# A change to a kernel

A Trainium2 kernel in raw Bass for eight cores. Each change is traced through the code before it is run; then its result is given, and at the end why.

## The inputs

From the reference program:

~~~python
kernel_name = 'mk_seq_preln_d1_jaxref_2048_d084f5'
def setup_inputs(seed: int = 0):
    np.random.seed(seed)
    _w = jnp.asarray
    def _L0_attn_setup():
        import jax, jax.numpy as jnp
        import numpy as np
        N_KV_HEAD = 8
        GROUP_SIZE = 4
        ROPE_BASE = 10000.0
        def _rope(x):
            t, d = (x.shape[-2], x.shape[-1])
            j = jnp.arange(d // 2, dtype=jnp.float32)
            theta = jnp.asarray(ROPE_BASE, jnp.float32) ** (-2.0 * j / d)
            pos = (jnp.arange(t, dtype=jnp.float32) + 1.0)[:, None]
            ang = pos * theta[None, :]
            C = jnp.concatenate([ang, ang], axis=-1)
            x2 = jnp.concatenate([-x[..., d // 2:], x[..., :d // 2]], axis=-1)
            return x * jnp.cos(C) + x2 * jnp.sin(C)
        key = jax.random.key(seed)
        ks = jax.random.split(key, 9)
        b, t, e = (2, 2048, 2048)
        kv = e // GROUP_SIZE
        s_in = 1.0 / np.sqrt(e)
        return {'x': jax.random.normal(ks[0], (b, t, e), jnp.float32), 'Wq': jax.random.normal(ks[1], (e, e), jnp.float32) * s_in, 'bq': jax.random.normal(ks[2], (e,), jnp.float32) * 0.01, 'Wk': jax.random.normal(ks[3], (kv, e), jnp.float32) * s_in, 'bk': jax.random.normal(ks[4], (kv,), jnp.float32) * 0.01, 'Wv': jax.random.normal(ks[5], (kv, e), jnp.float32) * s_in, 'bv': jax.random.normal(ks[6], (kv,), jnp.float32) * 0.01, 'Wo': jax.random.normal(ks[7], (e, e), jnp.float32) * s_in, 'bo': jax.random.normal(ks[8], (e,), jnp.float32) * 0.01}
    _L0_attn_in = _L0_attn_setup()
    def _L0_ffn_setup():
        import jax, jax.numpy as jnp
        import numpy as np
        D_HIDDEN = 2048
        D_EXPERT = 1408
        N_EXPERTS = 8
        TOP_K = 2
        N_SHARED = 2
        D_SHARED = D_EXPERT * N_SHARED
        key = jax.random.key(seed)
        ks = jax.random.split(key, 8)
        s = 0.02
        return {'x': jax.random.normal(ks[0], (4, 2048, D_HIDDEN), dtype=jnp.float32), 'W_g': jax.random.normal(ks[1], (D_HIDDEN, N_EXPERTS), dtype=jnp.float32) * s, 'Wg': jax.random.normal(ks[2], (N_EXPERTS, D_HIDDEN, D_EXPERT), dtype=jnp.float32) * s, 'Wu': jax.random.normal(ks[3], (N_EXPERTS, D_HIDDEN, D_EXPERT), dtype=jnp.float32) * s, 'Wd': jax.random.normal(ks[4], (N_EXPERTS, D_EXPERT, D_HIDDEN), dtype=jnp.float32) * s, 'Ws_gate': jax.random.normal(ks[5], (D_HIDDEN, D_SHARED), dtype=jnp.float32) * s, 'Ws_up': jax.random.normal(ks[6], (D_HIDDEN, D_SHARED), dtype=jnp.float32) * s, 'Ws_down': jax.random.normal(ks[7], (D_SHARED, D_HIDDEN), dtype=jnp.float32) * s}
    _L0_ffn_in = _L0_ffn_setup()
    _d = {
        "L0_attn_x": _L0_attn_in["x"],
        "L0_attn_Wq": _L0_attn_in["Wq"],
        "L0_attn_bq": _L0_attn_in["bq"],
        "L0_attn_Wk": _L0_attn_in["Wk"],
        "L0_attn_bk": _L0_attn_in["bk"],
        "L0_attn_Wv": _L0_attn_in["Wv"],
        "L0_attn_bv": _L0_attn_in["bv"],
        "L0_attn_Wo": _L0_attn_in["Wo"],
        "L0_attn_bo": _L0_attn_in["bo"],
        "L0_ffn_W_g": _L0_ffn_in["W_g"],
        "L0_ffn_Wg": _L0_ffn_in["Wg"],
        "L0_ffn_Wu": _L0_ffn_in["Wu"],
        "L0_ffn_Wd": _L0_ffn_in["Wd"],
        "L0_ffn_Ws_gate": _L0_ffn_in["Ws_gate"],
        "L0_ffn_Ws_up": _L0_ffn_in["Ws_up"],
        "L0_ffn_Ws_down": _L0_ffn_in["Ws_down"],
    }
    _x0 = _d["L0_attn_x"]
    _d["L0_attn_x"] = jax.random.normal(jax.random.fold_in(jax.random.key(seed), 1), (4, 2048, 2048), dtype=_x0.dtype)
    del _x0
    return _d
~~~

## The kernel

This version passes the check below. Parts that the changes do not touch are left out, as marked.

~~~python
import numpy as np
import ml_dtypes
import concourse.bass as bass
import concourse.mybir as mybir
from concourse.bass_utils import run_bass_kernel_spmd
F32 = mybir.dt.float32
BF16 = mybir.dt.bfloat16
I32 = mybir.dt.int32
AF = mybir.ActivationFunctionType
OP = mybir.AluOpType
AX = mybir.AxisListType
B, T, E = 4, 2048, 2048
H, G, D = 8, 4, 64
NQ = 1024
NEXP = 8
HID = 1408
NCH = 11
FT = 16
EPS = 1e-5
NEG = -30000.0
S0 = 384
SD = 256
ND = 6
OV0 = NEXP * S0
NSLOT = OV0 + ND * SD
# ... lines 26 to 32 stand in the diff
    def view(self, off, p0, p1, cols, dtype):
        return self.h[p0:p1, off:off + cols * mybir.dt.size(dtype)].bitcast(dtype)
def share(n, parts, k):
    return range(n * k // parts, n * (k + 1) // parts)
def build_program():
    nc = bass.Bass("TRN2", target_bir_lowering=False)
    pe, dve, act, pool, sp = nc.tensor, nc.vector, nc.scalar, nc.gpsimd, nc.sync
    def inp(name, shape, dt=F32):
        return nc.dram_tensor(name, shape, dt, kind="ExternalInput")
    dx = inp("x_tm", [T, E]).ap()
    dWk = inp("Wk_s", [4, 128, 2048]).ap()
    dWv = inp("Wv_s", [4, 128, 2048]).ap()
    dWq = inp("Wq_s", [4, 4, 128, 2048]).ap()
    dWo = inp("Wo_s", [4, 4, 128, 2048]).ap()
    hWg_r = inp("W_g", [E, NEXP])
    dSGU = inp("shared_gu", [2, NCH, 2, 128, E]).ap()
# ... lines 49 to 55 stand in the diff
    dmaskS = inp("maskS", [128, 256], BF16).ap()
    dmaskT = inp("maskT", [128, 512], BF16).ap()
    dconst = inp("consts", [128, 512]).ap()
    dout = nc.dram_tensor("out_tm", [NQ, E], F32, kind="ExternalOutput").ap()
    dx2 = nc.dram_tensor("x2s", [NQ, E], F32).ap()
    dxn2 = nc.dram_tensor("xn2s", [NQ, E], BF16).ap()
# ... lines 62 to 70 stand in the diff
        s = cm.__enter__()
        cms.append(cm)
        return s
    arena_cm = nc.sbuf_tensor("arena", [128, 207 * 1024], mybir.dt.uint8)
    M = Mem(arena_cm.__enter__())
    psum_cm = nc.psum_tensor("psum", [128, 4096], F32)
    psum = psum_cm.__enter__()
    def PS(bank, c0=0, c1=512, p0=0, p1=128):
        return psum[p0:p1, bank * 512 + c0:bank * 512 + c1]
    def PB(bank, c0=0, c1=1024, p0=0, p1=128):
        return psum[p0:p1, bank * 512 + c0 // 2:bank * 512 + c1 // 2].bitcast(BF16)
    O_K, O_V, R_Q, R_W, R_P, R_L = 6144, 38912, 55552, 88320, 153856, 186624
    I128b = M.view(0, 0, 128, 128, BF16)
# ... lines 84 to 102 left out
    rstd = [M.view(4432 + 4 * r, 0, 128, 1, F32) for r in range(4)]
    mp = [M.view(4448 + 64 * r, 0, 128, 16, F32).rearrange("p (g c) -> p g c", c=4) for r in range(3)]
    mneg = [M.view(4640 + 16 * r, 0, 128, 4, F32) for r in range(2)]
    mparts = [M.view(4704 + 16 * r, 0, 128, 8, BF16).rearrange("p (g c) -> p g c", c=2) for r in range(2)]
    rz = [M.view(4736 + 16 * r, 0, 128, 4, F32) for r in range(2)]
    st2 = M.view(4768, 0, 128, 24, F32)
    mv2 = M.view(4864, 0, 128, 2, F32)
    lnv2 = M.view(4872, 0, 128, 1, F32)
    rstd2 = M.view(4876, 0, 128, 1, F32)
    w1 = M.view(4880, 0, 128, 8, F32)
    w2 = M.view(4912, 0, 128, 8, F32)
    slot1 = M.view(4944, 0, 128, 8, I32)
# ... lines 115 to 123 stand in the diff
    nc.const_aps.register(F32, 0.0, fc[:, 0:1])
    nc.const_aps.register(F32, EPS, fc[:, 1:2])
    def load_act_set(idx):
        act.add_instruction(mybir.InstLoadActFuncSet(
            name=nc.get_next_instruction_name(), act_func_set_id=idx, ins=[], outs=[]))
    nc.all_engine_barrier()
    x_in = [M.view(R_Q + 8192 * r, 0, 128, E, F32) for r in range(3)]
    xT_odd = [M.view(R_Q + 24576 + 4096 * r, 0, 128, E, BF16) for r in range(2)]
    Wk = M.view(R_W, 0, 128, 8192, BF16)
    Wv = M.view(R_W + 16384, 0, 128, 8192, BF16)
    xT_own = [M.view(R_W + 32768 + 4096 * p, 0, 128, E, BF16) for p in range(8)]
    Wq = [M.view(o, 0, 128, 8192, BF16) for o in (R_P, R_P + 16384, R_W, R_W + 16384)]
    xn = [M.view(R_L + 4096 * r, 0, 128, E, BF16) for r in range(2)]
    tab_own = M.view(R_L + 8192, 0, 128, 1024, F32)
    tab = [M.view(R_L + 12288 + 512 * r, 0, 128, 128, F32) for r in range(3)]
    t1 = M.view(R_L + 13824, 0, 128, 512, F32)
# ... lines 140 to 155 stand in the diff
    s_tabo = sem("own_tables_loaded")
    s_wk = [sem(f"wk_loaded{r}") for r in range(4)]
    s_wv = sem("wv_loaded")
    s_wq = [sem(f"wq_loaded{r}") for r in range(4)]
    s_mv = sem("moments_done")
    s_rstd = sem("rstd_done")
    s_xn = sem("x_normed")
    s_xt = sem("x_turned")
    s_xe = sem("x_turned_copied")
    s_k = sem("k_product_done")
    s_kf = sem("k_product_read")
    s_kr = sem("k_rotated")
    s_kt = sem("k_turned")
    s_ke = sem("k_turned_copied")
    s_v = sem("v_product_done")
    s_ve = sem("v_copied")
    s_q = sem("q_product_done")
    s_qf = sem("q_product_read")
# ... lines 174 to 194 stand in the diff
                sp.wait_ge(s_xn, t - 2)
                sp.dma_start(out=x_in[t % 3], in_=dx[t * 128:(t + 1) * 128, :]).then_inc(s_x[t % 3], 16)
# ... lines 197 to 227 stand in the diff
        for j in range(18):
            if j < 16:
                act.wait_ge(s_mv, j + 1)
                act.activation(out=lnv[j % 4], in_=mv[j % 4][:, 1:2], func=AF.Ln, bias=EPS)
                act.drain()
                act.activation(out=rstd[j % 4], in_=lnv[j % 4], func=AF.Exp, scale=-0.5).then_inc(s_rstd, 1)
            if 1 <= j < 17:
                t = j - 1
                act.wait_ge(s_xt, t + 1)
                if t % 2 == 1 and t >= 5:
                    act.wait_ge(s_v, t - 3)
                act.copy(out=xT(t), in_=psum[:, (t % 2) * 1024:(t % 2) * 1024 + 1024].bitcast(BF16)).then_inc(s_xe, 1)
# ... lines 240 to 242 left out
                act.copy(out=va[:, t, :, 0:64], in_=PS(5).rearrange("p (h d) -> p h d", d=64)).then_inc(s_ve, 1)
                act.wait_ge(s_kt, t + 1)
                act.copy(out=kT[0:64, :, t * 128:(t + 1) * 128],
                         in_=PB(7, 0, 1024, 0, 64).rearrange("p (h t) -> p h t", t=128)).then_inc(s_ke, 1)
    def rope(ps, tb, out):
        p3 = ps.rearrange("p (h d) -> p h d", d=64)
        a3 = t1.rearrange("p (h d) -> p h d", d=64)
        b3 = t2.rearrange("p (h d) -> p h d", d=64)
        dve.tensor_tensor(out=a3, in0=p3, in1=tb[:, 0:64].unsqueeze(1).to_broadcast([128, 8, 64]), op=OP.mult)
        dve.tensor_tensor(out=b3[:, :, 0:32], in0=p3[:, :, 32:64],
                          in1=tb[:, 64:96].unsqueeze(1).to_broadcast([128, 8, 32]), op=OP.mult)
        return dve.tensor_tensor(out=b3[:, :, 32:64], in0=p3[:, :, 0:32],
# ... lines 255 to 260 stand in the diff
                dve.wait_ge(s_rstd, t + 1)
                if t >= 2:
                    dve.wait_ge(s_xt, t - 1)
                dve.tensor_scalar(out=xn[t % 2], in0=x_in[t % 3], scalar1=mv[t % 4][:, 0:1],
                                  scalar2=rstd[t % 4], op0=OP.subtract, op1=OP.mult).then_inc(s_xn, 1)
            if j < 16:
                dve.wait_ge(s_x[j % 3], 16 * (j // 3 + 1))
                for i in range(4):
# ... lines 269 to 279 stand in the diff
                dve.wait_ge(s_k, t + 1)
                rope(PS(4 + 2 * (t % 2)), tab[t % 3], kr).then_inc(s_kf, 1)
                dve.drain()
                if t >= 1:
                    dve.wait_ge(s_kt, t)
                dve.tensor_tensor(out=kr, in0=t1, in1=t2, op=OP.add).then_inc(s_kr, 1)
        dve.wait_ge(s_tabo, 16)
        for c in range(4):
            for p in range(8):
                n = c * 8 + p
                dve.wait_ge(s_q, n + 1)
                dve.drain()
# ... lines 292 to 295 left out
    def one_pe():
# ... lines 297 to 302 left out
                                 xn[t % 2][:, f * 128:(f + 1) * 128], I128b)
            m.then_inc(s_xt, 1)
        pe.wait_ge(s_const, 16)
        turn(0)
        for t in range(16):
            bank = 4 + 2 * (t % 2)
            pe.wait_ge(s_xe, t + 1)
            if t >= 2:
                pe.wait_ge(s_kf, t - 1)
            for f in range(FT):
                if t == 0 and f % 4 == 0:
                    pe.wait_ge(s_wk[f // 4], 16)
                pe.matmul(PS(bank), xT(t)[:, f * 128:(f + 1) * 128], Wk[:, f * 512:(f + 1) * 512],
                          start=(f == 0), stop=False)
            if t == 0:
                pe.wait_ge(s_brow, 16)
            pe.matmul(PS(bank), ones128[0:2, :], brow[:, 0:512], start=False, stop=True).then_inc(s_k, 1)
            if t < 15:
                turn(t + 1)
            if t == 0:
                pe.wait_ge(s_wv, 64)
            else:
                pe.wait_ge(s_ve, t)
            for f in range(FT):
                pe.matmul(PS(5), xT(t)[:, f * 128:(f + 1) * 128], Wv[:, f * 512:(f + 1) * 512],
                          start=(f == 0), stop=False)
            pe.matmul(PS(5), ones128[0:2, :], brow[:, 512:1024], start=False, stop=True).then_inc(s_v, 1)
            pe.wait_ge(s_kr, t + 1)
            if t >= 1:
                pe.wait_ge(s_ke, t)
# ... lines 333 to 338 stand in the diff
                n = c * 8 + p
                if n >= 4:
                    pe.wait_ge(s_qf, n - 3)
                elif n == 0:
                    pe.wait_ge(s_xe, 16)
                for f in range(FT):
                    pe.matmul(PS(n % 4), xT_own[p][:, f * 128:(f + 1) * 128], Wq[c][:, f * 512:(f + 1) * 512],
                              start=(f == 0), stop=False)
                pe.matmul(PS(n % 4), ones128[0:2, :], brow[:, 1024 + c * 512:1536 + c * 512],
                          start=False, stop=True).then_inc(s_q, 1)
    one_sync()
    one_pool()
    one_act()
    one_dve()
    one_pe()
    Wo = [M.view(R_W + 16384 * c, 0, 128, 8192, BF16) for c in range(4)]
    PT = [M.view(R_P + 1024 * r, 0, 128, 512, BF16) for r in range(16)]
    y = [M.view(R_P + 16384 + 4096 * r, 0, 128, E, BF16) for r in range(2)]
    yT = M.view(R_P + 24576, 0, 128, E, BF16)
# ... lines 358 to 363 stand in the diff
    PAIR = [7 - s // 8 for s in range(NSTEP)]
    NT = [2 * (PAIR[s] + 1) for s in range(NSTEP)]
    NS = [2 if NT[s] == 2 else 4 * ((NT[s] + 3) // 4) for s in range(NSTEP)]
    TILE0, ITEM0 = [0], [0]
    for s in range(NSTEP):
        TILE0.append(TILE0[-1] + NT[s])
        ITEM0.append(ITEM0[-1] + NS[s])
    NTILE = TILE0[-1]
    LAG = 6
    P_YT, P_WO, P_XT, P_LG, P_END = (0, 11), (22, 42, 62, 82), (123, 134), 145, 161
    P_RSTD, P_NORM = 106, 110
    POST0 = [TILE0[8 * (j + 1)] + LAG + 1 for j in range(8)]
    def post_units(m):
        for j in range(7):
# ... lines 378 to 384 stand in the diff
    s_qt = sem("q_turned")
    s_qe = sem("q_turned_copied")
    s_S = sem("scores_done")
    s_red = sem("scores_reduced")
    s_mm = sem("max_split")
    s_mt = sem("max_turned")
    s_me = sem("max_rows_copied")
    s_ST = sem("turned_scores_done")
    s_exp = sem("exp_done")
    s_av = sem("value_tile_done")
    s_yn = sem("y_normed")
    s_YT = sem("y_half_turned")
    s_ye = sem("y_half_copied")
    s_WO = sem("o_strip_done")
    s_xo = sem("o_strip_added")
    s_xre = sem("x_reloaded")
    s_x2s = sem("x2_stored")
    s_mv2 = sem("x2_moments_done")
    s_rs2 = sem("x2_rstd_done")
    s_xn2 = sem("x2_normed")
    s_xns = sem("norm_stored")
    s_XT = sem("norm_half_turned")
    s_xte = sem("norm_half_copied")
    s_LG = sem("logits_done")
# ... lines 409 to 418 stand in the diff
            if j:
                sp.wait_ge(s_xo, 4 * j)
            sp.dma_start(out=x_re, in_=dx[2 * p * 128:(2 * p + 1) * 128, :]).then_inc(s_xre, 16)
            sp.wait_ge(s_xo, 4 * (j + 1))
            sp.dma_start(out=dx2[rows, :], in_=x2).then_inc(s_x2s, 16)
            sp.wait_ge(s_xn2, j + 1)
            sp.dma_start(out=dxn2[rows, :], in_=xn2).then_inc(s_xns, 16)
    def two_pool():
        pool.wait_ge(s_q, 32)
# ... lines 428 to 434 stand in the diff
            pe.wait_ge(s_qd, (h // 2) * 8 + p + 1)
            if s >= 1:
                pe.wait_ge(s_qe, s)
            if s >= 3:
                pe.wait_ge(s_me, s - 2)
            for g in range(G):
                m = pe.transpose(PB(6, g * 128, (g + 1) * 128, 0, 64),
                                 QX[:, 2 * h + g // 2, p, (g % 2) * 64:(g % 2) * 64 + 64], I128b)
            m.then_inc(s_qt, 1)
        def scores(s, i):
            h, n, nk = s % 8, ITEM0[s] + i, NT[s] * 128
            if i == 0:
# ... lines 447 to 494 left out
        def post(j, q):
            p = 7 - j
            for hf in range(2):
                f = q - P_YT[hf]
                if 0 <= f < 8:
# ... lines 500 to 503 left out
                    elif q == P_YT[1]:
                        pe.wait_ge(s_ye, 2 * j + 1)
                    m = pe.transpose(PB(7, f * 128, (f + 1) * 128),
                                     y[j % 2][:, (8 * hf + f) * 128:(8 * hf + f + 1) * 128], I128b)
                    if f == 7:
                        m.then_inc(s_YT, 1)
            for c in range(4):
                f = q - P_WO[c]
                if f == 0:
                    if c == 0:
                        pe.wait_ge(s_ye, 2 * j + 2)
                        pe.wait_ge(s_wo, 256)
                        pe.wait_ge(s_bo, 16)
                    else:
                        pe.wait_ge(s_xo, 4 * j + c)
                    pe.matmul(PS(7), ones128[0:2, :], borow[:, c * 512:(c + 1) * 512], start=True, stop=False)
                elif 1 <= f < 17:
                    m = pe.matmul(PS(7), yT[:, (f - 1) * 128:f * 128], Wo[c][:, (f - 1) * 512:f * 512],
                                  start=False, stop=(f == 16))
                    if f == 16:
                        m.then_inc(s_WO, 1)
            for hf in range(2):
                f = q - P_XT[hf]
                if 0 <= f < 8:
                    if q == P_XT[0]:
                        pe.wait_ge(s_xn2, j + 1)
                    elif q == P_XT[1]:
                        pe.wait_ge(s_xte, 2 * j + 1)
                    m = pe.transpose(PB(7, f * 128, (f + 1) * 128),
                                     xn2[:, (8 * hf + f) * 128:(8 * hf + f + 1) * 128], I128b)
# ... lines 534 to 549 left out
        pe.matmul(PS(6), zeros128, M.view(0, 0, 128, 512, BF16), start=True, stop=True)
# ... lines 551 to 582 left out
    def two_dve():
        def reduce(s, i):
# ... lines 585 to 595 left out
            if i == NS[s] - 1:
# ... lines 597 to 605 left out
                dve.tensor_tensor(out=mparts[r][:, :, 1], in0=mneg[r], in1=mparts[r][:, :, 0],
                                  op=OP.subtract).then_inc(s_mm, 1)
# ... lines 608 to 618 left out
        def post(j, q):
            p = 7 - j
            for c in range(4):
                if q == P_WO[c] + 16:
                    cs = slice(c * 512, (c + 1) * 512)
# ... lines 624 to 627 left out
                    dve.wait_ge(s_WO, 4 * j + c + 1)
# ... lines 629 to 634 left out
            if q == P_NORM:
                dve.wait_ge(s_rs2, j + 1)
                if j:
                    dve.wait_ge(s_XT, 2 * j)
                    dve.wait_ge(s_xns, 16 * j)
                else:
                    dve.wait_ge(s_zx, 16)
                dve.tensor_scalar(out=xn2, in0=x2, scalar1=mv2[:, 0:1], scalar2=rstd2,
                                  op0=OP.subtract, op1=OP.mult).then_inc(s_xn2, 1)
            if q == P_END - 1:
                dve.wait_ge(s_LG, j + 1)
                dve.tensor_copy(lgt[:, p * 8:(p + 1) * 8], PS(7, 0, 8)).then_inc(s_lg, 1)
        dve.wait_ge(s_q, 32)
        dve.memset(xn2, 0.0).then_inc(s_zt, 1)
        for s in range(2):
# ... lines 650 to 655 stand in the diff
                    for i in share(NS[s + 2], NT[s], k):
                        reduce(s + 2, i)
                if n - LAG + 1 in TILE0[1:]:
                    y_norm(TILE0.index(n - LAG + 1) - 1)
                pu = post_units(n)
                if pu:
                    for q in pu[1]:
                        post(pu[0], q)
        for n in range(NTILE, NTILE + LAG + 1):
            if n - LAG + 1 in TILE0[1:]:
                y_norm(TILE0.index(n - LAG + 1) - 1)
            pu = post_units(n)
# ... lines 668 to 672 left out
    def two_act():
# ... lines 674 to 676 left out
        def copy_max(s):
            act.wait_ge(s_mt, s + 1)
            act.copy(out=qT[s % 4][64:66, :], in_=PB(6, 512, 1024, 0, 2)).then_inc(s_me, 1)
        def exps(s, k):
            n = TILE0[s] + k
            act.wait_ge(s_ST, n + 1)
            if n >= 16:
                act.wait_ge(s_av, n - 15)
            act.activation(out=PT[n % 16], in_=PS(3 + n % 2), func=AF.Exp,
                           bias=othmask if k == NT[s] - 1 else 0.0).then_inc(s_exp, 1)
        def post(j, q):
            p = 7 - j
            for hf in range(2):
                if q == P_YT[hf] + 7:
                    act.wait_ge(s_YT, 2 * j + hf + 1)
                    if j and hf == 0:
                        act.wait_ge(s_WO, 4 * j)
                    act.copy(out=yT[:, hf * 1024:(hf + 1) * 1024], in_=PB(7)).then_inc(s_ye, 1)
            if q == P_RSTD:
                act.wait_ge(s_mv2, j + 1)
                act.activation(out=lnv2, in_=mv2[:, 1:2], func=AF.Ln, bias=EPS)
                act.drain()
                act.activation(out=rstd2, in_=lnv2, func=AF.Exp, scale=-0.5).then_inc(s_rs2, 1)
            for hf in range(2):
                if q == P_XT[hf] + 7:
                    act.wait_ge(s_XT, 2 * j + hf + 1)
                    act.copy(out=QX[:, 8 * hf:8 * hf + 8, p, :],
                             in_=PB(7).rearrange("p (f t) -> p f t", t=128)).then_inc(s_xte, 1)
        for s in range(3):
            copy_q(s)
        copy_max(0)
        for s in range(NSTEP):
# ... lines 709 to 731 left out
    ring = [M.view(R_W + 4096 * r, 0, 128, E, BF16) for r in range(RING)]
    yst = [M.view(178432 + 8192 * r, 0, 128, E, F32) for r in range(2)]
    xg = [M.view(194816 + 4096 * r, 0, 128, E, BF16) for r in range(S0 // 128)]
    sg = [M.view(207104 + 1024 * r, 0, 128, 512, BF16) for r in range(2)]
    hid = M.view(O_K, 0, 128, NCH * NQ, BF16).rearrange("p (c t) -> p c t", t=NQ)
    O_X = O_K + 22528
    xgT = [M.view(O_X + 12288 * r, 0, 128, FT * S0, BF16).rearrange("p (f t) -> p f t", t=S0) for r in range(2)]
    gy = [M.view(o, 0, 128, E, F32) for o in (O_X, O_X + 8192, O_X + 16384, 194816)]
    xrow = [M.view(O_X + 4096 * r if r < 6 else 194816 + 4096 * (r - 6), 0, 128, E, BF16) for r in range(8)]
    rt = [M.view(209152 + 256 * r, 0, 128, 64, F32) for r in range(11)]
    def is_shared(u):
        return u == 0 or u == NU - 1
    def places(u):
        return NQ if is_shared(u) else S0 if u <= NEXP else SD
    def pieces(u):
        return [(0, 512), (512, 512)] if is_shared(u) else [(0, places(u))]
    ITEM, BLK, HALF = [0], [0], [0]
    for u in range(NU):
        ITEM.append(ITEM[-1] + NCH * len(pieces(u)))
        BLK.append(BLK[-1] + places(u) // 128)
        HALF.append(HALF[-1] + (0 if is_shared(u) else 2 * (places(u) // 128)))
    def first_place(u):
        return (u - 1) * S0 if u <= NEXP else OV0 + (u - 1 - NEXP) * SD
    def halves_beside(u, c):
# ... lines 756 to 769 stand in the diff
    s_h = sem("hidden_done")
    s_dn = sem("down_done")
    s_ev = sem("down_read")
    s_ld = [sem(f"rows_loaded{r}") for r in range(2)]
    s_sto = [sem(f"rows_stored{r}") for r in range(2)]
    s_ga = [sem(f"places_loaded{r}") for r in range(S0 // 128)]
    s_xr = [sem(f"norm_reloaded{r}") for r in range(8)]
    s_gt = sem("tokens_half_turned")
    s_gc = sem("tokens_half_copied")
    s_gy = [sem(f"results_gathered{r}") for r in range(4)]
    s_cb = sem("results_read")
    s_rd = sem("logits_shifted")
# ... lines 782 to 786 left out
    def strip_freed(i):
        u, k = i // 33, i % 33
        if k < 22:
            return (s_u if k % 2 else s_g), ITEM[u] + (k // 2 + 1) * len(pieces(u))
        return s_dn, 4 * BLK[u + 1]
    gu_bound = pool.to_reg(NEXP * 22 * 128 - 1)
    dn_bound = pool.to_reg(NEXP * NCH * 128 - 1)
    def strips_pool(lo, hi):
        for i in range(lo, hi):
            u, k, r = i // 33, i % 33, i % RING
            if i >= RING:
                pool.wait_ge(*strip_freed(i - RING))
# ... lines 799 to 819 stand in the diff
        pool.wait_ge(s_slot, 1)
        for p in range(8):
            pool.wait_ge(s_xr[p], 16)
            for sl in (slot1, slot2):
# ... lines 824 to 834 stand in the diff
        pool.wait_ge(s_sto[1], 16 * (last // 2))
        for n in range(16):
            sl = (slot1, slot2)[n % 2]
            if n >= 4:
                pool.wait_ge(s_cb, n - 3)
            pool.indirect_dma_start(
                out=gy[n % 4], out_offset=None, in_=dys,
                in_offset=bass.IndirectOffsetOnAxis(ap=sl[:, n // 2:n // 2 + 1], axis=0)).then_inc(s_gy[n % 4], 16)
    def three_sync():
        def load_places(u):
            if u >= 2:
                sp.wait_ge(s_gt, HALF[u])
            for b in range(places(u) // 128):
                row = first_place(u) + b * 128
                sp.dma_start(out=xg[b], in_=dxs[row:row + 128, :]).then_inc(s_ga[b], 16)
        sp.wait_ge(s_lg, 8)
        sp.wait_ge(s_x2s, 128)
        sp.wait_ge(s_xns, 128)
# ... lines 853 to 867 stand in the diff
        def store(dst, row, n):
            act.wait_ge(s_ev, 4 * (n + 1))
            act.dma_start(out=dst[row:row + 128, :], in_=yst[n % 2]).then_inc(s_sto[n % 2], 16)
        act.wait_ge(s_lg, 8)
        act.wait_ge(s_x2s, 128)
        act.wait_ge(s_xns, 128)
        load(dx2, 0, 0)
        load(dx2, 1, 1)
        act.wait_ge(s_rd, 1)
        act.activation(out=rt[1], in_=rt[0], func=AF.Exp).then_inc(s_rex, 1)
        load_act_set(18)
        for u in range(NU):
            for c in range(NCH):
# ... lines 881 to 886 left out
                for k in halves_beside(u, c):
                    b, hf = k // 2, k % 2
                    act.wait_ge(s_gt, HALF[u + 1] + k + 1)
                    act.copy(out=xgT[(u + 1) % 2][:, 8 * hf:8 * hf + 8, b * 128:(b + 1) * 128],
                             in_=PB(7).rearrange("p (f t) -> p f t", t=128)).then_inc(s_gc, 1)
            nb = places(u) // 128
            if u == NU - 1:
# ... lines 894 to 904 left out
        for r in range(2):
            act.wait_ge(s_sto[r], 16 * ((BLK[NU] + 1 - r) // 2))
    def three_pe():
# ... lines 908 to 917 left out
        for u in range(NU):
            for c in range(NCH):
                for i, (c0, w) in enumerate(pieces(u)):
# ... lines 921 to 925 left out
                    for k, done in ((0, s_g), (1, s_u)):
# ... lines 927 to 929 left out
                        for f in range(FT):
                            rhs = QX[:, f, 4 * i:4 * i + 4, :] if is_shared(u) else xgT[u % 2][:, f, 0:w]
                            m = pe.matmul(PS(2 * (n % 2) + k, 0, w), ring[j % RING][:, f * 128:(f + 1) * 128], rhs,
# ... lines 933 to 936 left out
                for k in halves_beside(u, c):
                    b, hf, n = k // 2, k % 2, HALF[u + 1] + k
                    if hf == 0:
                        uses = sum(1 for v in range(1, u + 2) if b < places(v) // 128)
# ... lines 941 to 943 left out
                    for f in range(8):
                        m = pe.transpose(PB(7, f * 128, (f + 1) * 128),
                                         xg[b][:, (8 * hf + f) * 128:(8 * hf + f + 1) * 128], I128b)
                    m.then_inc(s_gt, 1)
            for b in range(places(u) // 128):
                for q in range(4):
# ... lines 950 to 952 left out
                    for c in range(NCH):
# ... lines 954 to 957 left out
                        m = pe.matmul(PS(4 + n % 3), hid[:, c, b * 128:(b + 1) * 128],
                                      ring[j % RING][:, q * 512:(q + 1) * 512], start=(c == 0), stop=(c == NCH - 1))
                    m.then_inc(s_dn, 1)
    def three_dve():
# ... lines 962 to 967 left out
        def route():
# ... lines 969 to 974 left out
            dve.tensor_tensor(out=e8(d), in0=e8(lgt), in1=over_experts(m1), op=OP.subtract).then_inc(s_rd, 1)
# ... lines 976 to 1003 left out
        def place():
# ... lines 1005 to 1020 left out
            dve.tensor_tensor(out=base, in0=end, in1=nt, op=OP.subtract)
# ... lines 1022 to 1042 left out
            dve.tensor_scalar(out=end, in0=eid, scalar1=float(NCH * 128), scalar2=pid, op0=OP.mult, op1=OP.add)
            dve.drain()
            dve.tensor_copy(idx_gu, nt[:, 0:ND])
            dve.tensor_copy(idx_dn, end[:, 0:ND]).then_inc(s_slot, 1)
        def combine(b):
            n = BLK[NU - 1] + b
# ... lines 1049 to 1059 left out
        for u in range(NU):
            for c in range(NCH):
# ... lines 1062 to 1069 left out
            if u == NU - 1:
                combine(0)
            for b in range(places(u) // 128):
                n = BLK[u] + b
                for q in range(4):
                    cs = slice(q * 512, (q + 1) * 512)
# ... lines 1076 to 1085 left out
                if u == NU - 1 and b < 7:
# ... lines 1087 to 1097 left out
def core_out(c, outputs):
    tok = (np.asarray(own_tiles(c)[0::2])[:, None] * 128 + np.arange(128)[None, :]).ravel()
    return tok, outputs["out_tm"]
def _host_tables(tiles):
    pos = np.asarray(tiles)[:, None] * 128 + np.arange(128)[None, :] + 1.0
    j = np.arange(D // 2, dtype=np.float64)
    ang = pos[:, :, None] * 10000.0 ** (-2.0 * j / D)
    cos, sin = np.cos(ang), np.sin(ang)
    return np.concatenate([cos, cos, -sin, sin], -1).astype(np.float32)
def _host_masks(c):
    q = np.arange(128)
    causal = q[None, :] <= q[:, None]
    other = NEG if c % 2 == 0 else 0.0
    mS = np.concatenate([np.where(causal, 0.0, NEG), np.full((128, 128), other)], 1)
    mT = np.tile(np.where(causal.T, 0.0, NEG), (1, 4))
    return mS.astype(ml_dtypes.bfloat16), mT.astype(ml_dtypes.bfloat16), other
def _host_consts(other):
    raw = np.zeros((128, 2048), np.uint8)
    def put(off, a):
        b = np.ascontiguousarray(a).view(np.uint8).reshape(128, -1)
        raw[:, off:off + b.shape[1]] = b
    r = np.arange(128)
    put(0, np.eye(128).astype(ml_dtypes.bfloat16))
    put(256, (r[:, None] < r[None, :]).astype(ml_dtypes.bfloat16))
    put(512, np.ones((128, 128), ml_dtypes.bfloat16))
    fc = np.zeros((128, 8), np.float32)
    fc[:, 1], fc[:, 2] = EPS, other
    put(1024, fc)
    e = np.arange(8, dtype=np.float32)
    def rows(v):
        return np.tile(np.asarray(v, np.float32).reshape(1, -1), (128, 1))
    put(1056, rows(np.tile(8 - e, 8)))
    put(1312, rows(e[None, :] <= e[:, None]))
    put(1568, rows(e * S0))
    put(1600, rows(OV0 - S0 * (e + 1)))
    put(1632, rows(e))
    put(1664, r.astype(np.float32).reshape(128, 1))
    return raw.view(np.float32)
def _host_strips(W):
    WT = np.asarray(W, np.float32).T
    n = WT.shape[1] // 512
    a = WT.reshape(4, 4, 128, n, 512).transpose(3, 0, 2, 1, 4)
    return np.ascontiguousarray(a.reshape(n, 4, 128, 2048))
def _host_gu(g, u):
    out = np.empty((NCH, 2, 128, E), np.float32)
    for k, w in enumerate((g, u)):
        out[:, k] = w.reshape(FT, 128, NCH, 128).transpose(2, 1, 0, 3).reshape(NCH, 128, E)
    return out
def _host_ffn(Wg, Wu, Wd, Wsg, Wsu, Wsd):
    Wg, Wu, Wd, Wsg, Wsu, Wsd = (np.asarray(w, np.float32) for w in (Wg, Wu, Wd, Wsg, Wsu, Wsd))
    sgu = np.stack([_host_gu(Wsg[:, v * HID:(v + 1) * HID], Wsu[:, v * HID:(v + 1) * HID]) for v in range(2)])
    rgu = np.stack([_host_gu(Wg[e], Wu[e]) for e in range(NEXP)])
    return dict(shared_gu=sgu, shared_dn=np.ascontiguousarray(Wsd.reshape(2, NCH, 128, E)),
                routed_gu=rgu.reshape(-1, E), routed_dn=np.ascontiguousarray(Wd.reshape(-1, E)))
_PROG_CACHE = {}
def kernel(L0_attn_x, L0_attn_Wq, L0_attn_bq, L0_attn_Wk, L0_attn_bk,
           L0_attn_Wv, L0_attn_bv, L0_attn_Wo, L0_attn_bo,
           L0_ffn_W_g, L0_ffn_Wg, L0_ffn_Wu, L0_ffn_Wd,
           L0_ffn_Ws_gate, L0_ffn_Ws_up, L0_ffn_Ws_down):
    x = np.asarray(L0_attn_x, np.float32)
    weights = dict(Wq_s=_host_strips(L0_attn_Wq), Wk_s=_host_strips(L0_attn_Wk)[0],
                   Wv_s=_host_strips(L0_attn_Wv)[0], Wo_s=_host_strips(L0_attn_Wo),
                   W_g=np.asarray(L0_ffn_W_g, np.float32))
# ... lines 1161 to 1167 stand in the diff
        tiles = own_tiles(c)
        tab = _host_tables(tiles)
        mS, mT, other = _host_masks(c)
        m = dict(weights)
        m.update(x_tm=np.ascontiguousarray(x[c // 2].reshape(16, 128, E)[tiles].reshape(T, E)),
                 rope_tab=tab, rope_own=np.ascontiguousarray(tab[0::2].transpose(1, 0, 2).reshape(128, 1024)),
                 maskS=mS, maskT=mT, consts=_host_consts(other))
        in_maps.append(m)
    key = "prog"
    if key not in _PROG_CACHE:
        _PROG_CACHE[key] = build_program()
    nc = _PROG_CACHE[key]
    res = run_bass_kernel_spmd(nc, in_maps, core_ids=list(range(8)))
    out = np.empty((B, T, E), np.float32)
    for c in range(8):
        tok, rows = core_out(c, res.results[c])
        out[c // 2, tok, :] = rows
    return out
~~~

## The check

Each version is built for the chip and then run in the instruction-level simulator with its race detector on. The run must end, and the outputs must be finite and agree with the reference within bounds. A version can fail by a data race, a semaphore race, a deadlock, NaN or inf, wrong values, a read of memory that it has not written, or a refusal by the build. The simulator fills memory that was never written with NaN and refuses most reads of bytes that still belong to an earlier tile. The race detector takes semaphore waits and drains, with what follows from them, as order. Queue order serves between TensorE's matmuls and transposes, except in the row-tile case below; on another engine it does not order a compute instruction's write after an earlier compute instruction's read, whatever the distance. It also counts as data races, when nothing orders them, two engines on one PSUM bank and 32-partition quadrant, reads included; two matmuls from different row tiles of one tiling mode into one bank and quadrant; and two Pool instructions in which different Q7 cores both read or both write the same 16 partitions, the cores being counted from each operand's start partition. A wait on an engine's compute instruction covers its earlier compute instructions. Most reads of SBUF or PSUM bytes last written under another tensor's name are refused, padding included.

## Change 1, to the kernel above

~~~diff
--- before.py
+++ after.py
@@ -26,7 +26,6 @@
 NBLK = NSLOT // 128
 NU = 2 + NEXP + ND
 RING = 22
-CONV = 112
 class Mem:
     def __init__(self, handle):
         self.h = handle
@@ -49,7 +48,7 @@
     dSDN = inp("shared_dn", [2, NCH, 128, E]).ap()
     dRGU = inp("routed_gu", [NEXP * NCH * 2 * 128, E]).ap()
     dRDN = inp("routed_dn", [NEXP * NCH * 128, E]).ap()
-    dbias = inp("bias_kvqo", [128, 40]).ap()
+    dbias = inp("bias_kvqo", [1, 5120]).ap()
     dones = inp("ones_rows", [2, H * T], BF16).ap()
     dtab = inp("rope_tab", [16, 128, 128]).ap()
     dtabo = inp("rope_own", [128, 1024]).ap()
@@ -62,9 +61,6 @@
     dacc = nc.dram_tensor("accs", [NQ, E], F32).ap()
     dys = nc.dram_tensor("ys", [NSLOT, E], F32).ap()
     dxs = nc.dram_tensor("xs", [NSLOT, E], BF16).ap()
-    dbhl = nc.dram_tensor("bias_parts", [2, 5120], BF16).ap()
-    dCGU = nc.dram_tensor("routed_gu_bf", [NEXP * NCH * 2 * 128, E], BF16).ap()
-    dCDN = nc.dram_tensor("routed_dn_bf", [NEXP * NCH * 128, E], BF16).ap()
     cms = []
     def sem(name):
         cm = nc.semaphore(name)
@@ -115,9 +111,6 @@
     slot2 = M.view(4976, 0, 128, 8, I32)
     idx_gu = M.view(5008, 0, 128, ND, I32)
     idx_dn = M.view(5040, 0, 128, ND, I32)
-    bias = M.view(5072, 0, 128, 40, F32)
-    bhi = M.view(5232, 0, 128, 40, BF16)
-    blo = M.view(5312, 0, 128, 40, BF16)
     kT = M.view(O_K, 0, 128, H * T, BF16).rearrange("p (h t) -> p h t", t=T)
     va = M.view(O_V, 0, 128, 16 * H * 65, BF16).rearrange("p (t h d) -> p t h d", h=H, d=65)
     QX = M.view(R_Q, 0, 128, FT * NQ, BF16).rearrange("p (f b t) -> p f b t", b=8, t=128)
@@ -140,16 +133,17 @@
     t2 = M.view(R_L + 15872, 0, 128, 512, F32)
     kr = M.view(R_L + 17920, 0, 128, 512, BF16)
     brow = M.view(R_L + 18944, 0, 2, 3072, BF16)
+    braw = M.view(R_Q + 16384, 0, 1, 3072, F32)
+    blo = M.view(R_Q + 28672, 0, 1, 1024, BF16)
+    blo_q = M.view(R_P + 16384, 0, 1, 2048, BF16)
     s_const = sem("consts_loaded")
     s_mask = sem("masks_loaded")
     s_wgr = sem("router_weights_loaded")
     s_bin = sem("bias_loaded")
     s_bs = sem("bias_split")
-    s_bst = sem("bias_parts_stored")
-    s_brow = sem("bias_rows_loaded")
+    s_brow = sem("bias_second_rows_moved")
     s_ones = sem("ones_column_written")
     s_one2 = sem("ones_rows_loaded")
-    s_cv = [sem(f"expert_rounded{e}") for e in range(NEXP)]
     s_qd = sem("q_rotated")
     s_x = [sem(f"x_loaded{r}") for r in range(3)]
     s_tab = [sem(f"table_loaded{r}") for r in range(3)]
@@ -174,21 +168,20 @@
     def xT(t):
         return xT_own[t // 2] if t % 2 == 0 else xT_odd[(t // 2) % 2]
     def one_sync():
+        sp.dma_start(out=braw, in_=dbias[:, 0:3072]).then_inc(s_bin, 16)
         sp.dma_start(out=x_in[0], in_=dx[0:128, :]).then_inc(s_x[0], 16)
         sp.dma_start(out=M.view(0, 0, 128, 512, F32), in_=dconst).then_inc(s_const, 16)
-        sp.dma_start(out=bias, in_=dbias).then_inc(s_bin, 16)
         sp.dma_start(out=x_in[1], in_=dx[128:256, :]).then_inc(s_x[1], 16)
         for t in range(3):
             sp.dma_start(out=tab[t], in_=dtab[t]).then_inc(s_tab[t], 16)
         sp.dma_start(out=tab_own, in_=dtabo).then_inc(s_tabo, 16)
         sp.dma_start(out=maskS, in_=dmaskS).then_inc(s_mask, 16)
         sp.dma_start(out=maskT, in_=dmaskT).then_inc(s_mask, 16)
+        sp.wait_ge(s_bs, 1)
+        sp.dma_start(out=brow[1:2, 0:1024], in_=blo).then_inc(s_brow, 16)
+        sp.wait_ge(s_bs, 2)
+        sp.dma_start(out=brow[1:2, 1024:3072], in_=blo_q).then_inc(s_brow, 16)
         sp.dma_start(out=x_in[2], in_=dx[256:384, :]).then_inc(s_x[2], 16)
-        sp.wait_ge(s_bs, 1)
-        for k, part in ((0, bhi), (1, blo)):
-            sp.dma_start(out=dbhl[k].rearrange("(p j) -> p j", j=40), in_=part).then_inc(s_bst, 16)
-        sp.wait_ge(s_bst, 32)
-        sp.dma_start(out=brow, in_=dbhl[:, 0:3072]).then_inc(s_brow, 16)
         sp.dma_start(out=kT[64:66, :, :], in_=dones.rearrange("a (h t) -> a h t", t=T)).then_inc(s_one2, 16)
         for t in range(3, 17):
             if t < 16:
@@ -197,31 +190,22 @@
             if t >= 4:
                 sp.wait_ge(s_kf, t - 3)
                 sp.dma_start(out=tab[(t - 1) % 3], in_=dtab[t - 1]).then_inc(s_tab[(t - 1) % 3], 16)
-    def round_weights(lo, hi):
-        for i in range(lo, hi):
-            e, k = i // 15, i % 15
-            if k < 11:
-                rows = slice(e * 2816 + k * 256, e * 2816 + (k + 1) * 256)
-                pool.dma_start(out=dCGU[rows, :], in_=dRGU[rows, :]).then_inc(s_cv[e], 16)
-            else:
-                rows = slice(e * 1408 + (k - 11) * 352, e * 1408 + (k - 10) * 352)
-                pool.dma_start(out=dCDN[rows, :], in_=dRDN[rows, :]).then_inc(s_cv[e], 16)
     def one_pool():
         for i in range(4):
             pool.dma_start(out=Wk[:, i * 2048:(i + 1) * 2048], in_=dWk[i]).then_inc(s_wk[i], 16)
         for i in range(4):
             pool.dma_start(out=Wv[:, i * 2048:(i + 1) * 2048], in_=dWv[i]).then_inc(s_wv, 16)
         for c in range(2):
+            if c == 1:
+                pool.wait_ge(s_brow, 32)
             for i in range(4):
                 pool.dma_start(out=Wq[c][:, i * 2048:(i + 1) * 2048], in_=dWq[c, i]).then_inc(s_wq[c], 16)
         pool.dma_start(out=wgr.rearrange("p (a b) -> p a b", b=8),
                        in_=bass.AP(hWg_r, 0, [[NEXP, 128], [128 * NEXP, FT], [1, NEXP]])).then_inc(s_wgr, 16)
-        round_weights(0, 16)
         pool.wait_ge(s_v, 16)
         for c in range(2, 4):
             for i in range(4):
                 pool.dma_start(out=Wq[c][:, i * 2048:(i + 1) * 2048], in_=dWq[c, i]).then_inc(s_wq[c], 16)
-        round_weights(16, 30)
     def one_act():
         load_act_set(6)
         act.wait_ge(s_const, 16)
@@ -255,6 +239,10 @@
                                  in1=tb[:, 96:128].unsqueeze(1).to_broadcast([128, 8, 32]), op=OP.mult)
     def one_dve():
         dve.memset(va[:, :, :, 64:65], 1.0).then_inc(s_ones, 1)
+        dve.wait_ge(s_bin, 16)
+        dve.tensor_copy(brow[0:1, 0:1024], braw[:, 0:1024])
+        dve.drain()
+        dve.tensor_tensor(out=blo, in0=braw[:, 0:1024], in1=brow[0:1, 0:1024], op=OP.subtract).then_inc(s_bs, 1)
         for j in range(18):
             if 1 <= j < 17:
                 t = j - 1
@@ -269,11 +257,11 @@
                     dve.bn_stats(out=st[j % 3][:, i * 6:(i + 1) * 6], in_=x_in[j % 3][:, i * 512:(i + 1) * 512])
                 dve.drain()
                 dve.bn_aggr(out=mv[j % 4], in_=st[j % 3]).then_inc(s_mv, 1)
-            if j == 0:
-                dve.wait_ge(s_bin, 16)
-                dve.tensor_copy(bhi, bias)
+            if j == 1:
+                dve.tensor_copy(brow[0:1, 1024:3072], braw[:, 1024:3072])
                 dve.drain()
-                dve.tensor_tensor(out=blo, in0=bias, in1=bhi, op=OP.subtract).then_inc(s_bs, 1)
+                dve.tensor_tensor(out=blo_q, in0=braw[:, 1024:3072], in1=brow[0:1, 1024:3072],
+                                  op=OP.subtract).then_inc(s_bs, 1)
             if j >= 2:
                 t = j - 2
                 dve.wait_ge(s_tab[t % 3], 16 * (t // 3 + 1))
@@ -333,6 +321,7 @@
             for h in range(H):
                 m = pe.transpose(PB(7, h * 128, (h + 1) * 128, 0, 64), kr[:, h * 64:(h + 1) * 64], I128b)
             m.then_inc(s_kt, 1)
+        pe.wait_ge(s_brow, 32)
         for c in range(4):
             pe.wait_ge(s_wq[c], 64)
             for p in range(8):
@@ -358,6 +347,8 @@
     xn2 = M.view(R_P + 28672, 0, 128, E, BF16)
     qT = [M.view(R_L + 1024 * r, 0, 128, 512, BF16) for r in range(4)]
     borow = M.view(R_L + 4096, 0, 2, 2048, BF16)
+    boraw = M.view(R_L + 16384, 0, 1, 2048, F32)
+    bolo = M.view(R_P + 24576, 0, 1, 2048, BF16)
     x_re = M.view(R_L + 8192, 0, 128, E, F32)
     x2 = M.view(R_L + 16384, 0, 128, E, F32)
     NSTEP = 64
@@ -378,7 +369,9 @@
             if POST0[j] <= m < POST0[j + 1]:
                 return j, share(P_END, POST0[j + 1] - POST0[j], m - POST0[j])
         return None
-    s_bo = sem("bo_rows_loaded")
+    s_boin = sem("bo_loaded")
+    s_bos = sem("bo_split")
+    s_bo = sem("bo_second_row_moved")
     s_zt = sem("zeros_written")
     s_zx = sem("places_cleared")
     s_wo = sem("wo_loaded")
@@ -409,10 +402,12 @@
     s_lg = sem("logits_copied")
     def two_sync():
         sp.wait_ge(s_qd, 32)
-        sp.dma_start(out=borow, in_=dbhl[:, 3072:5120]).then_inc(s_bo, 16)
+        sp.dma_start(out=boraw, in_=dbias[:, 3072:5120]).then_inc(s_boin, 16)
         sp.wait_ge(s_zt, 1)
         sp.dma_start(out=dxs.rearrange("(p a) e -> p a e", p=128),
                      in_=xn2.unsqueeze(1).to_broadcast([128, NBLK, E])).then_inc(s_zx, 16)
+        sp.wait_ge(s_bos, 1)
+        sp.dma_start(out=borow[1:2, :], in_=bolo).then_inc(s_bo, 16)
         for j in range(8):
             p = 7 - j
             rows = slice(p * 128, (p + 1) * 128)
@@ -428,7 +423,6 @@
         for c in range(4):
             for i in range(4):
                 pool.dma_start(out=Wo[c][:, i * 2048:(i + 1) * 2048], in_=dWo[c, i]).then_inc(s_wo, 16)
-        round_weights(30, CONV)
     def two_pe():
         def turn_q(s):
             p, h = PAIR[s], s % 8
@@ -650,6 +644,11 @@
             for i in range(NS[s]):
                 reduce(s, i)
         for s in range(NSTEP):
+            if s == 2:
+                dve.wait_ge(s_boin, 16)
+                dve.tensor_copy(borow[0:1, :], boraw)
+                dve.drain()
+                dve.tensor_tensor(out=bolo, in0=boraw, in1=borow[0:1, :], op=OP.subtract).then_inc(s_bos, 1)
             for k in range(NT[s]):
                 n = TILE0[s] + k
                 if s + 2 < NSTEP:
@@ -756,14 +755,9 @@
         if u + 1 < NU and 5 <= c < 5 + HALF[u + 2] - HALF[u + 1]:
             return [c - 5]
         return []
-    def by_sync(i):
-        return 1 <= i // 33 <= NEXP
     def strip_here(i):
-        r = i % RING
-        same = sum(by_sync(k) == by_sync(i) for k in range(r, i + 1, RING))
-        return (s_fs if by_sync(i) else s_fp)[r], 16 * same
-    s_fp = [sem(f"strip_loaded_by_pool{r}") for r in range(RING)]
-    s_fs = [sem(f"strip_loaded_by_sync{r}") for r in range(RING)]
+        return s_f[i % RING], 16 * (i // RING + 1)
+    s_f = [sem(f"strip_loaded{r}") for r in range(RING)]
     s_g = sem("gate_done")
     s_u = sem("up_done")
     s_si = sem("silu_done")
@@ -799,21 +793,18 @@
             if is_shared(u):
                 v = 0 if u == 0 else 1
                 rows = dSGU[v, k // 2, k % 2] if k < 22 else dSDN[v, k - 22]
-                pool.dma_start(out=ring[r], in_=rows).then_inc(s_fp[r], 16)
+                pool.dma_start(out=ring[r], in_=rows).then_inc(s_f[r], 16)
+            elif u <= NEXP:
+                rows = (dRGU[((u - 1) * 22 + k) * 128:((u - 1) * 22 + k + 1) * 128, :] if k < 22 else
+                        dRDN[((u - 1) * NCH + k - 22) * 128:((u - 1) * NCH + k - 21) * 128, :])
+                pool.dma_start(out=ring[r], in_=rows).then_inc(s_f[r], 16)
             else:
                 j = u - 1 - NEXP
-                table, idx, k0, bound = (dCGU, idx_gu, k, gu_bound) if k < 22 else (dCDN, idx_dn, k - 22, dn_bound)
+                table, idx, k0, bound = (dRGU, idx_gu, k, gu_bound) if k < 22 else (dRDN, idx_dn, k - 22, dn_bound)
                 pool.indirect_dma_start(
                     out=ring[r], out_offset=None, in_=table,
                     in_offset=bass.IndirectOffsetOnAxis(ap=idx[:, j:j + 1], axis=0),
-                    element_offset=k0 * 128 * E, bounds_check=bound, oob_is_err=False).then_inc(s_fp[r], 16)
-    def strips_sync(u, lo, hi):
-        for k in range(lo, hi):
-            i = 33 * u + k
-            sp.wait_ge(*strip_freed(i - RING))
-            rows = (dCGU[((u - 1) * 22 + k) * 128:((u - 1) * 22 + k + 1) * 128, :] if k < 22 else
-                    dCDN[((u - 1) * NCH + k - 22) * 128:((u - 1) * NCH + k - 21) * 128, :])
-            sp.dma_start(out=ring[i % RING], in_=rows).then_inc(s_fs[i % RING], 16)
+                    element_offset=k0 * 128 * E, bounds_check=bound, oob_is_err=False).then_inc(s_f[r], 16)
     def three_pool():
         pool.wait_ge(s_WO, 32)
         strips_pool(0, RING)
@@ -824,11 +815,7 @@
                 pool.indirect_dma_start(
                     out=dxs, out_offset=bass.IndirectOffsetOnAxis(ap=sl[:, p:p + 1], axis=0),
                     in_=xrow[p], in_offset=None).then_inc(s_sc, 16)
-        round_weights(CONV, 15 * NEXP)
-        strips_pool(RING, 33)
-        for e in range(NEXP):
-            pool.wait_ge(s_cv[e], 240)
-        strips_pool(33 * (NEXP + 1), 33 * NU)
+        strips_pool(RING, 33 * NU)
         last = BLK[NU - 1]
         pool.wait_ge(s_u, ITEM[NU - 1])
         pool.wait_ge(s_sto[0], 16 * ((last + 1) // 2))
@@ -853,15 +840,8 @@
         for p in range(8):
             sp.dma_start(out=xrow[p], in_=dxn2[p * 128:(p + 1) * 128, :]).then_inc(s_xr[p], 16)
         sp.wait_ge(s_sc, 256)
-        load_places(1)
         for u in range(1, NU - 1):
-            if u <= NEXP:
-                sp.wait_ge(s_cv[u - 1], 240)
-                strips_sync(u, 0, 8)
-            if u + 1 < NU - 1:
-                load_places(u + 1)
-            if u <= NEXP:
-                strips_sync(u, 8, 33)
+            load_places(u)
     def three_act():
         def load(src, b, n):
             act.dma_start(out=yst[n % 2], in_=src[b * 128:(b + 1) * 128, :]).then_inc(s_ld[n % 2], 16)
@@ -1161,7 +1141,7 @@
     weights.update(_host_ffn(L0_ffn_Wg, L0_ffn_Wu, L0_ffn_Wd, L0_ffn_Ws_gate,
                              L0_ffn_Ws_up, L0_ffn_Ws_down))
     weights["bias_kvqo"] = np.concatenate(
-        [np.asarray(b, np.float32) for b in (L0_attn_bk, L0_attn_bv, L0_attn_bq, L0_attn_bo)]).reshape(128, 40)
+        [np.asarray(b, np.float32) for b in (L0_attn_bk, L0_attn_bv, L0_attn_bq, L0_attn_bo)]).reshape(1, 5120)
     weights["ones_rows"] = np.ones((2, H * T), ml_dtypes.bfloat16)
     in_maps = []
     for c in range(8):
~~~

### Trace

1. Hunks in order.
 - `CONV` is dropped. `dbias` becomes [1, 5120]. DRAM `dbhl`, `dCGU`, `dCDN` and tiles `bias`, `bhi`, `blo` [128, 40] are dropped.
 - New phase-one views: `braw` at R_Q+16384, `blo` at R_Q+28672, `blo_q` at R_P+16384. `s_bst` and `s_cv` go.
 - `one_sync`: the `braw` load comes first; two moves into `brow[1:2]` both raise `s_brow`; `x_in[2]` loads after them.
 - `one_pool`: `round_weights` goes; a wait `s_brow, 32` precedes Wq[1].
 - `one_dve`: the split is made in two parts, before the loop and at j == 1. `one_pe`: `s_brow, 32` before the Q products.
 - Phase two: `boraw`, `bolo`, `s_boin`, `s_bos`; `two_sync` and `two_dve` split `bo`; `two_pool` loses its rounding.
 - Phase three: one `s_f` per ring slot, all strips by Pool from fp32 tables, `strips_sync` removed, the u loop of `three_sync` loads places only. The host reshapes the bias to (1, 5120).

2. Phase-one bytes. `braw` is 3072*4 = 12288 bytes: R_Q+16384 to R_Q+28672, over `x_in[2]` (16384 to 24576) and `xT_odd[0]` (24576 to 28672). `blo` is 2048 bytes in `xT_odd[1]`. `blo_q` is 4096 bytes at the start of Wq[1].

3. Does the load of `x_in[2]` overwrite `braw` too soon? SP issues it after `sp.wait_ge(s_bs, 2)`. The second `s_bs` increment is on the tensor_tensor that reads `braw[:, 1024:3072]`, and it covers earlier DVE reads. It closes there.

4. Does ACT write `xT_odd[0]` (t = 1) over `braw`? `act.wait_ge(s_xt, 2)` follows the turn of xn[1], which DVE writes at j = 2, after the j == 1 split in its queue. Turn's own wait is in left-out lines 297 to 302; given the dependence on `s_xn`, the increment for t = 1 covers the earlier split.

5. `blo_q` against Wq[1]: DVE writes it, SP's second move reads it, and Pool's `pool.wait_ge(s_brow, 32)` precedes the Wq[1] loads. 32 is the total of both moves, so it means both have landed. Closed. The operands of both splits lie on partition 0 in SBUF, so they start in one quadrant, and a `dve.drain()` stands between the copy and the subtract.

6. Can the start deadlock? SP waits for `s_bs` 1, which needs only `s_bin`; `s_bs` 2 needs DVE j = 0 and 1, which need `x_in[0]` and `x_in[1]`, issued earlier, and `s_rstd` 1 from ACT. `x_in[2]` is first read at j = 2. No cycle.

7. The PE's first wait on `s_brow`. The writers are:
 `sp.dma_start(out=brow[1:2, 0:1024], in_=blo).then_inc(s_brow, 16)`
 `sp.wait_ge(s_bs, 2)`
 `sp.dma_start(out=brow[1:2, 1024:3072], in_=blo_q).then_inc(s_brow, 16)`
 The reader at t == 0 is `pe.wait_ge(s_brow, 16)`, before the matmul on `brow[:, 0:512]`. Must the 16 come from the first move? SP issues the second move once `s_bs` is 2. That increment comes from DVE at j == 1, which needs `s_rstd` 1 and the load of `x_in[1]`; none of the printed lines on that path waits for `s_brow` or for the PE.
 The second move can therefore be in flight before the first has fully landed and before the PE passes its wait.

8. Does sharing SP's queue order them? The Trainium skill's DMA page says completion is not FIFO per issuing engine, and that two DMAs in flight on one semaphore can fill a wait early; on HWDGE the issuing sequencer also writes 16 − k at once. With value 16 made of, for instance, part of the first move's increments and part of the second's, the PE could read row 1 of `brow[:, 0:512]` before it is written. The passing version had one `brow` DMA and a wait of 16, where 16 was the whole count. Here 16 is half of 32, and nothing separates the two increments. This is a wait that different increments can meet, fixed by the dependence graph on every schedule.

9. The later waits of 32 (Pool before Wq[1], PE before Q) are full counts. `s_bs` waits 1 and 2 are engine increments from one queue, and DVE is strict FIFO. Only the 16 is affected. `xT_odd[1]`, written at t = 3, comes behind that same 16.

10. Phase two, `boraw`: 8192 bytes at R_L+16384, over t2's tail, `kr` and `brow`. SP waits `s_qd, 32`, which follows all Q products and DVE rotations. `x2` lies on the same bytes; DVE writes it after `dve.wait_ge(s_WO, 1)`, and the PE's strip follows `pe.wait_ge(s_bo, 16)`, behind `s_bos`. Closed. `s_bo` has one DMA, so its 16 is whole.

11. `bolo` is at R_P+24576, the bytes of `yT`. DVE writes it at s == 2, after its own `dve.wait_ge(s_q, 32)`, so Wq[1] is finished with. SP's move reads it. Does the first write of `yT` wait for that read? ACT copies `yT[:, 0:1024]` at q = P_YT[0]+7 = 7 and the second half at q = 18, behind `s_YT` 1 and 2. The printed wait on `s_bo` is the PE's at q = P_WO[0] = 22. The chain from DVE through y to `s_YT` covers the writing of `bolo`, not the DMA's read of it. SP's later DMAs are not waited for before that either. Lines 500 to 503 are left out; on the printed lines this is an unordered write after a DMA read, a second fault, though in time the move should be long over.

12. Phase three. Strip i goes to slot i % 22. Pool waits `strip_freed(i - 22)` before each reload, and the PE frees a strip only after using it, so `s_f[r]` has one load in flight per slot and `16 * (i // RING + 1)` is exact: i = 0 gives 16, i = 22 gives 32. The last strip, 33*16 − 1 = 527, is in slot 21 and gives 16*24 = 384, the slot's 24 uses. The loads from `dRGU` and `dRDN` cast fp32 to bf16 and are issued by Pool, where the skill allows a cast. The tables keep their row counts, so the bounds still hold.

13. Places: `load_places(1)` follows `s_sc, 256`; u >= 2 waits `s_gt, HALF[u]`. Pool issues the scatters before strip 22, so SP's wait for 256 does not depend on later strips. The removed `s_cv` waits go with the removed bf16 tables.

14. Weighing. The split arithmetic, the space overlaps of phase one and the ring counts close. Two faults remain: the wait of 16 on `s_brow`, open to increments of two unordered DMAs, met at t = 0 of phase one; and the `yT` write against the `bolo` read, met in phase two. The first comes earlier and is certain in the dependence graph, so the forecast is a semaphore race on `s_brow`, with the data race on `yT` as the runner-up.

Verdict before the run: it fails with a semaphore race (chance of passing: 9 in 100).

### Result

The version failed with a semaphore race.

~~~text
SemaphoreRace: PE (I-874) waits for semaphore $105 bias_second_rows_moved >= 16, which can be met by SP (I-65) (incremented it to 16) and also by SP (I-67) (incremented it to 32): on hardware the wait may pass after either.
~~~

## Trying a fix

Steps 7 and 8 found this: I-874 is the PE's wait for 16 at t == 0, I-65 the first brow move and I-67 the second. A wait on s_brow must separate the moves. Step 11's yT write needs the bolo move's end too.

~~~diff
--- before.py
+++ after.py
@@ -181,4 +181,5 @@
         sp.dma_start(out=brow[1:2, 0:1024], in_=blo).then_inc(s_brow, 16)
         sp.wait_ge(s_bs, 2)
+        sp.wait_ge(s_brow, 16)
         sp.dma_start(out=brow[1:2, 1024:3072], in_=blo_q).then_inc(s_brow, 16)
         sp.dma_start(out=x_in[2], in_=dx[256:384, :]).then_inc(s_x[2], 16)
@@ -691,4 +692,6 @@
                     if j and hf == 0:
                         act.wait_ge(s_WO, 4 * j)
+                    elif hf == 0:
+                        act.wait_ge(s_bo, 16)
                     act.copy(out=yT[:, hf * 1024:(hf + 1) * 1024], in_=PB(7)).then_inc(s_ye, 1)
             if q == P_RSTD:
~~~

The second move now follows the full 16 of the first, so its increment is ordered after those the PE counts. The first move needs only s_bs 1, so no cycle arises. ACT's wait on s_bo orders both yT halves after the read of bolo; the split at s == 2 needs nothing from post. The counts stay 32 and 16. A fault in phase three, hidden until now, is the remaining risk. Chance of passing: 85 in 100.

The patched version passed the check.

The pass confirms that SP's wait for 16 between the two moves removes the race, and nothing hidden behind it was reported; it was not run on a chip. The wait cures the fault, but gives up the overlap of the moves and also holds back SP's load of `x_in[2]`. A PE wait for 32 was another place. ACT's wait, which rests on step 11 with lines 500 to 503 unseen, was not tested alone.

## Why change 1 failed

The rule, from the message, is that a wait must not be one that different increments can meet. Where the counted increments are a DMA's, as here, an increment that the wait does not count is harmless only when it is ordered after the wait, or after the increments that were counted. Before the change one DMA filled all of `brow`, so 16 was its whole count.

A run on a chip could go wrong. By the Trainium skill's DMA page, stale reads of this kind were seen on trn2, so the PE could multiply row 1 of `brow` before it lands (not run).

The trace in hindsight. The forecast was right. Steps 7 and 8 decided it, and step 9's reading of the waits of 32 as full counts agrees with the code.

Step 4 rested on left-out lines for the turn's wait, and step 10 on left-out lines for what raises `s_qd`. Step 11's second fault, ACT's first write of `yT` against SP's read of `bolo`, also had hidden lines beside it, and no run settled it: the only message names `s_brow`, and the patched version carries both mends. On the printed lines that version does not have it, since `act.wait_ge(s_bo, 16)` now precedes that copy when j is 0.

To carry over. When one DMA into a buffer becomes two on the same semaphore, recheck every wait for a partial count: the early count can be met by either DMA unless the second is held back until the first has landed or the waiter has passed. Otherwise wait for the full count, or give each DMA its own semaphore.
